# LSTM loop rotated by one time slot: forget sums moved beside the transposed gates in PSUM, one fused gate activation, and a multiply-reduce cell update

A Trainium2 kernel in raw Bass, reviewed for correctness before it was run.

## The reference

~~~python
import numpy as np
import jax
import jax.numpy as jnp
def _softmax(x, axis=-1):
    return jax.nn.softmax(x, axis=axis)
def _gelu(x):
    return jax.nn.gelu(x, approximate=True)
def _silu(x):
    return jax.nn.silu(x)
def _sigmoid(x):
    return jax.nn.sigmoid(x)
def _layernorm(x, axis=-1, eps=1e-05):
    m = jnp.mean(x, axis=axis, keepdims=True)
    v = jnp.var(x, axis=axis, keepdims=True)
    return (x - m) / jnp.sqrt(v + eps)
def _scatter_add(tgt, idx, src, axis=0):
    return tgt.at[idx].add(src)
def _segment_sum(src, seg, n):
    return jax.ops.segment_sum(src, seg, n)
kernel_name = 'mk_cond_resid_d2_seqx_r4_0dcb30'
def setup_inputs(seed: int=0):
    np.random.seed(seed)
    _w = jnp.asarray
    def _rec_inputs():
        import jax
        import jax.numpy as jnp
        _rk = jax.random.key(seed)
        x = -0.000125 + 0.9999 * jax.random.normal(jax.random.fold_in(_rk, 1), (2, 1024, 256), jnp.float32)
        _lenS = 1024 - jax.random.randint(jax.random.fold_in(_rk, 7), (2,), 0, max(1, 1024 // 4) + 1, jnp.int32)
        _lenS2 = 1024 - jax.random.randint(jax.random.fold_in(_rk, 8), (2,), 0, max(1, 1024 // 4) + 1, jnp.int32)
        cond_1024 = -0.00493535 + 1.00056 * jax.random.normal(jax.random.fold_in(_rk, 11), (2, 256), jnp.float32)
        return (x, cond_1024)
    x, cond_1024 = _rec_inputs()
    def _L0_cond_setup():
        import jax, jax.numpy as jnp
        import numpy as np
        N, T, D, H = (64, 128, 256, 256)
        def lstm_scan(x, h0, Wx, Wh, b):
            xW = jnp.einsum('ntd,dg->ntg', x, Wx) + b
            Hdim = h0.shape[1]
            c0 = jnp.zeros_like(h0)
            def step(carry, xw_t):
                prev_h, prev_c = carry
                a = xw_t + prev_h @ Wh
                i = jax.nn.sigmoid(a[:, :Hdim])
                f = jax.nn.sigmoid(a[:, Hdim:2 * Hdim])
                o = jax.nn.sigmoid(a[:, 2 * Hdim:3 * Hdim])
                g = jnp.tanh(a[:, 3 * Hdim:])
                next_c = f * prev_c + i * g
                next_h = o * jnp.tanh(next_c)
                return ((next_h, next_c), next_h)
            _, hs = jax.lax.scan(step, (h0, c0), jnp.swapaxes(xW, 0, 1))
            return jnp.swapaxes(hs, 0, 1)
        key = jax.random.key(seed)
        k1, k2, k3, k4 = jax.random.split(key, 4)
        x = jax.random.normal(k1, (N, T, D), dtype=jnp.float32)
        h0 = jax.random.normal(k2, (N, H), dtype=jnp.float32)
        Wx = jax.random.normal(k3, (D, 4 * H), dtype=jnp.float32) / np.sqrt(D)
        Wh = jax.random.normal(k4, (H, 4 * H), dtype=jnp.float32) / np.sqrt(H)
        b = jnp.zeros((4 * H,), dtype=jnp.float32)
        return {'x': x, 'h0': h0, 'Wx': Wx, 'Wh': Wh, 'b': b}
    _L0_cond_all = _L0_cond_setup()
    _L0_cond_in = {k: v for k, v in _L0_cond_all.items() if k in ('Wx', 'Wh', 'b')}
    del _L0_cond_all
    def _L1_cond_setup():
        import jax, jax.numpy as jnp
        import numpy as np
        IN_FEATURES = 256
        OUT_FEATURES = 256
        BATCH = 32
        SEQ = 256
        EPS = 1e-08
        key = jax.random.key(seed)
        k1, k2, k3 = jax.random.split(key, 3)
        Efou = jax.random.normal(k1, (BATCH, SEQ, IN_FEATURES), dtype=jnp.float32)
        y = jax.random.normal(k2, (BATCH, IN_FEATURES), dtype=jnp.float32)
        weight = jax.random.normal(k3, (IN_FEATURES, OUT_FEATURES), dtype=jnp.float32)
        return {'Efou': Efou, 'y': y, 'weight': weight}
    _L1_cond_all = _L1_cond_setup()
    _L1_cond_in = {k: v for k, v in _L1_cond_all.items() if k in ('weight',)}
    del _L1_cond_all
    return {'x': x, 'cond_1024': cond_1024, 'L0_cond_Wx': _L0_cond_in['Wx'], 'L0_cond_Wh': _L0_cond_in['Wh'], 'L0_cond_b': _L0_cond_in['b'], 'L1_cond_weight': _L1_cond_in['weight']}
def reference(x, cond_1024, L0_cond_Wx, L0_cond_Wh, L0_cond_b, L1_cond_weight):
    import jax
    import jax.numpy as jnp
    def _L0_cond_ref(x, h0, Wx, Wh, b):
        import jax, jax.numpy as jnp
        import numpy as np
        N, T, D, H = (64, 128, 256, 256)
        def lstm_scan(x, h0, Wx, Wh, b):
            xW = jnp.einsum('ntd,dg->ntg', x, Wx) + b
            Hdim = h0.shape[1]
            c0 = jnp.zeros_like(h0)
            def step(carry, xw_t):
                prev_h, prev_c = carry
                a = xw_t + prev_h @ Wh
                i = jax.nn.sigmoid(a[:, :Hdim])
                f = jax.nn.sigmoid(a[:, Hdim:2 * Hdim])
                o = jax.nn.sigmoid(a[:, 2 * Hdim:3 * Hdim])
                g = jnp.tanh(a[:, 3 * Hdim:])
                next_c = f * prev_c + i * g
                next_h = o * jnp.tanh(next_c)
                return ((next_h, next_c), next_h)
            _, hs = jax.lax.scan(step, (h0, c0), jnp.swapaxes(xW, 0, 1))
            return jnp.swapaxes(hs, 0, 1)
        return lstm_scan(x, h0, Wx, Wh, b)
    def _L1_cond_ref(Efou, y, weight):
        import jax, jax.numpy as jnp
        import numpy as np
        IN_FEATURES = 256
        OUT_FEATURES = 256
        BATCH = 32
        SEQ = 256
        EPS = 1e-08
        scale = 1.0 / np.sqrt(np.float32(weight.shape[0]))
        ys = y * scale
        d = jax.lax.rsqrt(jnp.einsum('bi,io->bo', ys * ys, weight * weight) + EPS)
        out = jnp.einsum('bsi,io->bso', Efou * ys[:, None, :], weight) * d[:, None, :]
        return out
    x = x + _L0_cond_ref(x, cond_1024, L0_cond_Wx, L0_cond_Wh, L0_cond_b)
    x = x + _L1_cond_ref(x, cond_1024, L1_cond_weight)
    return x
_drawn_inputs = setup_inputs
def setup_inputs(seed=0):
    import zlib
    import numpy as np
    out = dict(_drawn_inputs(seed))
    spreads = {'L0_cond_b': (0.0, 0.1)}
    factors = {}
    for name, (base, spread) in spreads.items():
        noise = np.random.default_rng([zlib.crc32(name.encode()), seed]).standard_normal(out[name].shape)
        drawn = base * np.exp(spread * noise) if base else spread * noise
        out[name] = jnp.asarray(drawn.astype(out[name].dtype))
    for name, factor in factors.items():
        out[name] = (out[name] * factor).astype(out[name].dtype)
    return out
~~~

## The kernel before

This version passed the check below.

~~~python
import concourse.bass as bass
from concourse import mybir
from contextlib import ExitStack
P = 128
EPS = 1e-8
F32 = mybir.dt.float32
ACT = mybir.ActivationFunctionType
ALU = mybir.AluOpType
def build(nc, xT_in, condT_in, Wx, Wh, bT, bC, w, outT):
    D, B, SEQ = xT_in.shape
    K = D // P
    G = 4
    Q = P // G
    I_, F_, O_, G_ = range(G)
    PAIR = 2
    TURNED = (I_, G_)
    STILL = (F_, O_)
    T = 4
    ROWS = T * B
    NBODY = SEQ // T
    SCAN = 3
    WARM = 32
    AT_X = 256
    NOUT = 512
    NCH = SEQ // NOUT
    ctx = ExitStack()
    with ctx:
        def sb(name, shape):
            return ctx.enter_context(nc.sbuf_tensor(name, shape, F32))
        def sem(name):
            return ctx.enter_context(nc.semaphore(name))
        wx_sb = sb("wx_sb", [P, K, G * D])
        wh_sb = sb("wh_sb", [P, K, G * D])
        bias_sb = sb("bias_sb", [P, PAIR * D])
        bias_col = sb("bias_col", [P, PAIR * K])
        picks = sb("picks", [P, Q])
        xh = sb("xh", [P, K, B, SEQ + T])
        xp = sb("xp", [P, K, ROWS])
        hst = sb("hst", [P, K, T * ROWS])
        parts = sb("parts", [P, K, 2 * B * SCAN])
        fgate = sb("fgate", [P, K, B])
        ogate = sb("ogate", [P, K, B])
        cell = sb("cell", [P, K, B * SCAN])
        zeros = sb("zeros", [P, P])
        tanhc = sb("tanhc", [P, K, B])
        warmed = sb("warmed", [P, 1])
        condT = sb("condT", [P, K, B])
        ysq = sb("ysq", [P, K, B])
        yscale = sb("yscale", [P, K, B])
        w_sb = sb("w_sb", [P, K, D])
        wsq = sb("wsq", [P, K, D])
        demod = sb("demod", [P, K, B])
        wmod = sb("wmod", [P, B, K, D])
        ores = sb("ores", [P, 2, NOUT])
        pA = [ctx.enter_context(nc.psum_tensor(f"pA{j}", [P, 512], F32)) for j in range(K)]
        pT = [ctx.enter_context(nc.psum_tensor(f"pT{j}", [P, 512], F32)) for j in range(K)]
        pS = ctx.enter_context(nc.psum_tensor("pS", [P, PAIR * K, 512], F32))
        pD, pX, pO = pS[:, 0, :], pT[0][:, AT_X:AT_X + PAIR * K * ROWS], pA
        x_begun, x_loaded, cond_loaded, w_loaded, wx_loaded, wh_loaded, bias_loaded = (sem(n) for n in (
            "x_begun", "x_loaded", "cond_loaded", "w_loaded", "wx_loaded", "wh_loaded", "bias_loaded"))
        out_written = [sem(f"out_written{n}") for n in range(2)]
        bias_zeroed, buffers_zeroed, operands_ready = (sem(n) for n in (
            "bias_zeroed", "buffers_zeroed", "operands_ready"))
        ys_ready, squares_ready, demod_summed, demod_added, demod_rooted, demod_ready, wmod_ready = (sem(n) for n in (
            "ys_ready", "squares_ready", "demod_summed", "demod_added", "demod_rooted", "demod_ready", "wmod_ready"))
        picks_zeroed, xp_ready, x_summed, zeros_ready, filled, xh_ready, layer_summed, result_ready = (sem(n) for n in (
            "picks_zeroed", "xp_ready", "x_summed", "zeros_ready", "filled", "xh_ready", "layer_summed", "result_ready"))
        sums_ready = [sem(f"sums_ready{j}") for j in range(K)]
        fsum_ready = [sem(f"fsum_ready{j}") for j in range(K)]
        osum_ready = [sem(f"osum_ready{j}") for j in range(K)]
        turned_ready = [sem(f"turned_ready{j}") for j in range(K)]
        fgate_ready = [sem(f"fgate_ready{j}") for j in range(K)]
        parts_ready = [sem(f"parts_ready{j}") for j in range(K)]
        x_carried = [sem(f"x_carried{n}") for n in range(PAIR)]
        cell_ready = [sem(f"cell_ready{j}") for j in range(K)]
        tanh_ready = [sem(f"tanh_ready{j}") for j in range(K)]
        h_ready = [sem(f"h_ready{j}") for j in range(K)]
        block = ctx.enter_context(nc.Block())
        XCUT = [0, 64, 384, 704, SEQ]
        UNITS = [(b, ch, o) for ch in range(NCH) for b in range(B) for o in range(K)]
        def two(of, c, j, step):
            return of.rearrange("p (g d) -> p g d", d=D)[:, ::step, j * P + c * Q:j * P + (c + 1) * Q]
        def tile(of, c, j, g):
            lo = g * D + j * P + c * Q
            return of[:, lo:lo + Q]
        def h_slot(t):
            return (ROWS + B) * t
        @block.sync
        def _(sp):
            sp.dma_start(wx_sb[:, :, :], Wx.rearrange("(k p) g -> p k g", p=P)).then_inc(wx_loaded, 16)
            for k in range(K):
                sp.dma_start(xh[:, k, :, 0:XCUT[1]], xT_in[k * P:(k + 1) * P, :, 0:XCUT[1]]).then_inc(x_begun, 16)
            sp.wait_ge(h_ready[0], 2 * T)
            for lo, hi in zip(XCUT[1:], XCUT[2:]):
                for k in range(K):
                    sp.dma_start(xh[:, k, :, lo:hi], xT_in[k * P:(k + 1) * P, :, lo:hi]).then_inc(x_loaded, 16)
            sp.dma_start(w_sb[:, :, :], w.rearrange("(k p) o -> p k o", p=P)).then_inc(w_loaded, 16)
            for n, (b, ch, o) in enumerate(UNITS):
                sp.wait_ge(result_ready, n + 1)
                sp.dma_start(outT[o * P:(o + 1) * P, b, ch * NOUT:(ch + 1) * NOUT], ores[:, n % 2, :]).then_inc(out_written[n % 2], 16)
            for n in range(2):
                sp.wait_ge(out_written[n], 16 * (len(UNITS) // 2))
        @block.gpsimd
        def _(pool):
            pool.memset(bias_sb[:, :], 0.0).then_inc(bias_zeroed, 1)
            pool.memset(xh[:, :, :, SEQ:SEQ + T], 0.0).then_inc(xh_ready, T)
            def spread(t):
                pool.tensor_copy(xp[:, :, :].rearrange("p k (t b) -> p k b t", b=B), xh[:, :, :, t]).then_inc(xp_ready, 1)
            pool.wait_ge(x_begun, 16 * K)
            spread(slice(0, T))
            def bodies(lo, hi, aside=None):
                with pool.Fori(lo, hi) as it:
                    pool.wait_ge(filled, it + 1)
                    spread(bass.ds(it * T + T, T))
                    for s in range(T):
                        for j in range(K):
                            pool.wait_ge(h_ready[j], it * T + (s + 2))
                        at = h_slot((s + 1) % T)
                        now = xh[:, :, :, bass.ds(it * T + s, 1)]
                        pool.tensor_tensor(now, now, hst[:, :, at:at + B].unsqueeze(3), ALU.add).then_inc(xh_ready, 1)
                        if s == 0 and aside is not None:
                            aside()
            def squares(k):
                pool.tensor_tensor(wsq[:, k, :], w_sb[:, k, :], w_sb[:, k, :], ALU.mult).then_inc(squares_ready, 1)
            def modulated(b, k):
                pool.tensor_tensor(wmod[:, b, k, :], w_sb[:, k, :], yscale[:, k, b:b + 1].broadcast_to([P, D]),
                                   ALU.mult).then_inc(wmod_ready, 1)
            EARLY = XCUT[1] // T - 2
            bodies(0, EARLY)
            pool.wait_ge(x_loaded, 16 * K * (len(XCUT) - 2))
            pool.wait_ge(w_loaded, 16)
            pool.wait_ge(ys_ready, 1)
            for k in range(K):
                bodies(EARLY + k, EARLY + k + 1, lambda: squares(k))
            for n in range(B * K):
                bodies(EARLY + K + n, EARLY + K + n + 1, lambda: modulated(n // K, n % K))
            bodies(EARLY + K + B * K, NBODY)
        @block.scalar
        def _(act):
            act.dma_start(wh_sb[:, :, :], Wh.rearrange("(k p) g -> p k g", p=P)).then_inc(wh_loaded, 16)
            act.dma_start(condT[:, :, :], condT_in.rearrange("p (k b) -> p k b", k=K)).then_inc(cond_loaded, 16)
            act.wait_ge(bias_zeroed, 1)
            for n, g in enumerate(TURNED):
                act.dma_start(bias_sb[0:1, n * D:(n + 1) * D], bT[:, g * D:(g + 1) * D]).then_inc(bias_loaded, 16)
            act.dma_start(bias_col[:, :], bC[:, F_ * K:(O_ + 1) * K]).then_inc(bias_loaded, 16)
            act.wait_ge(zeros_ready, 1)
            act.activation(warmed[:, :], zeros[:, 0:1], ACT.Sigmoid)
            with act.Fori(0, NBODY) as it:
                for t in range(T):
                    cols = slice(B * t, B * (t + 1))
                    for j in range(K):
                        act.wait_ge(fsum_ready[j], it * T + (t + 1))
                        act.activation(fgate[:, j, :], pS[:, j, cols], ACT.Sigmoid).then_inc(fgate_ready[j], 1)
                        act.wait_ge(turned_ready[j], it * T + (t + 1))
                        act.activation(parts[:, j, 2:12].rearrange("p (q r) -> p q r", q=PAIR)[:, :, 0:SCAN + 1:SCAN],
                                       pT[j][:, 0:PAIR * Q].rearrange("p (q r) -> p q r", q=PAIR)[:, :, cols],
                                       ACT.Sigmoid).then_inc(parts_ready[j], 1)
                    for j in range(K):
                        act.wait_ge(osum_ready[j], it * T + (t + 1))
                        act.activation(ogate[:, j, :], pS[:, K + j, cols], ACT.Sigmoid)
                        act.wait_ge(cell_ready[j], it * T + (t + 1))
                        act.activation(tanhc[:, j, :], cell[:, j, SCAN - 1::SCAN], ACT.Tanh, scale=2.0).then_inc(tanh_ready[j], 1)
            act.wait_ge(demod_added, 1)
            act.activation(demod[:, :, :], demod[:, :, :], ACT.Sqrt).then_inc(demod_rooted, 1)
        @block.tensor
        def _(pe):
            def fill_bias(j):
                for c in range(G):
                    last = pe.matmul(pA[j][c * Q:(c + 1) * Q, 0:PAIR * Q].rearrange("p (g u) -> p g u", u=Q), picks[:, :],
                                     two(bias_sb[:, :], c, j, 1), start=True, stop=False, skip_group_check=True)
                return last
            def fill_x(j, k):
                for c in range(G):
                    last = pe.matmul(pA[j][c * Q:c * Q + ROWS, 0:PAIR * Q].rearrange("p (g u) -> p g u", u=Q), xp[:, k, :],
                                     two(wx_sb[:, k, :], c, j, G_), start=False, stop=False, skip_group_check=True)
                return last
            def sum_x(n, k):
                for c in range(G):
                    last = pe.matmul(pX[c * Q:(c + 1) * Q, n * ROWS:(n + 1) * ROWS], tile(wx_sb[:, k, :], c, n % K, STILL[n // K]),
                                     xp[:, k, :], start=(k == 0), stop=(k == K - 1), skip_group_check=True)
                return last
            XSUMS = [(n, k) for n in range(PAIR * K) for k in range(K)]
            XSHARE = [XSUMS[0:3], XSUMS[3:6], XSUMS[6:8]]
            def turned(t, j, k):
                lo, M = ROWS * t, B * (t + 1)
                for c in range(G):
                    last = pe.matmul(pA[j][c * Q:c * Q + M, 0:PAIR * Q].rearrange("p (g u) -> p g u", u=Q), hst[:, k, lo:lo + M],
                                     two(wh_sb[:, k, :], c, j, G_), start=False, stop=True, skip_group_check=True)
                return last
            def still(t, g, j, k, cs=range(G)):
                n = STILL.index(g) * K + j
                for c in cs:
                    last = pe.matmul(pS[c * Q:(c + 1) * Q, n, B * t:B * (t + 1)], tile(wh_sb[:, k, :], c, j, g),
                                     hst[:, k, h_slot(t):h_slot(t) + B], start=False, stop=True, skip_group_check=True)
                return last
            def filler(start):
                pe.matmul(pA[0][0:Q, P:2 * P], picks[:, :], zeros[:, :], start=start, stop=True, skip_group_check=True)
            pe.wait_ge(zeros_ready, 1)
            pe.wait_ge(operands_ready, 1)
            for n in range(PAIR * K):
                for c in range(G):
                    pe.matmul(pS[c * Q:(c + 1) * Q, n, 0:ROWS], picks[:, :], zeros[:, 0:ROWS], start=True, stop=True)
            for _ in range(WARM):
                filler(True)
            pe.wait_ge(operands_ready, 3)
            for j in range(K):
                fill_bias(j)
            pe.wait_ge(xp_ready, 1)
            for n, k in XSUMS:
                last = sum_x(n, k)
            last.then_inc(x_summed, 1)
            for j in range(K):
                for k in range(K):
                    last = fill_x(j, k)
            last.then_inc(filled, 1)
            pe.wait_ge(operands_ready, 4)
            with pe.Fori(0, NBODY) as it:
                for t in range(T):
                    pe.wait_ge(h_ready[0], it * T + (t + 1))
                    turned(t, 0, 0)
                    turned(t, 1, 0)
                    if t == 0:
                        pe.wait_ge(x_carried[0], it + 1)
                    still(t, F_, 0, 0)
                    pe.wait_ge(h_ready[1], it * T + (t + 1))
                    turned(t, 0, 1).then_inc(sums_ready[0], 1)
                    still(t, F_, 0, 1).then_inc(fsum_ready[0], 1)
                    still(t, F_, 1, 0)
                    turned(t, 1, 1).then_inc(sums_ready[1], 1)
                    still(t, F_, 1, 1).then_inc(fsum_ready[1], 1)
                    if t == 0:
                        pe.wait_ge(x_carried[1], it + 1)
                    for j in range(K):
                        still(t, O_, j, 0)
                        still(t, O_, j, 1).then_inc(osum_ready[j], 1)
                    if t < T - 1:
                        if t == 0:
                            pe.wait_ge(xp_ready, it + 2)
                        pe.wait_ge(parts_ready[0], it * (2 * T) + 2 * (t + 1))
                        for n, k in XSHARE[t]:
                            last = sum_x(n, k)
                        if t == T - 2:
                            last.then_inc(x_summed, 1)
                    else:
                        pe.wait_ge(turned_ready[1], it * T + T)
                        for j in range(K):
                            fill_bias(j)
                        for j in range(K):
                            for k in range(K):
                                last = fill_x(j, k)
                        last.then_inc(filled, 1)
                        pe.wait_ge(xh_ready, it * T + (2 * T - 1))
            pe.wait_ge(squares_ready, K)
            pe.wait_ge(x_carried[0], NBODY + 1)
            for o in range(K):
                for k in range(K):
                    last = pe.matmul(pD[:, o * B:(o + 1) * B], wsq[:, k, o * P:(o + 1) * P], ysq[:, k, :],
                                     start=(k == 0), stop=(k == K - 1))
            last.then_inc(demod_summed, 1)
            pe.wait_ge(wmod_ready, B * K)
            pe.wait_ge(xh_ready, T + SEQ)
            for n, (b, ch, o) in enumerate(UNITS):
                if n >= 2:
                    pe.wait_ge(result_ready, n - 1)
                for k in range(K):
                    last = pe.matmul(pO[n % 2][:, :], wmod[:, b, k, o * P:(o + 1) * P],
                                     xh[:, k, b, ch * NOUT:(ch + 1) * NOUT], start=(k == 0), stop=(k == K - 1))
                last.then_inc(layer_summed, 1)
        @block.vector
        def _(dve):
            dve.memset(picks[:, :], 0.0).then_inc(picks_zeroed, 1)
            dve.memset(zeros[:, :], 0.0).then_inc(zeros_ready, 1)
            dve.wait_ge(picks_zeroed, 1)
            dve.memset(picks[0:1, 0:ROWS], 1.0).then_inc(operands_ready, 1)
            dve.memset(parts[:, :, :], 0.0).then_inc(buffers_zeroed, 1)
            dve.memset(cell[:, :, :], 0.0).then_inc(buffers_zeroed, 1)
            dve.memset(hst[:, :, :], 0.0).then_inc(buffers_zeroed, 1)
            dve.wait_ge(buffers_zeroed, 3)
            dve.memset(parts[:, :, 1:B * SCAN:SCAN], 1.0)
            dve.memset(parts[:, :, B * SCAN:2 * B * SCAN:SCAN], -0.5)
            dve.wait_ge(cond_loaded, 16)
            dve.tensor_scalar(yscale[:, :, :], condT[:, :, :], 1.0 / D ** 0.5, None, ALU.mult).then_inc(ys_ready, 1)
            dve.wait_ge(ys_ready, 1)
            dve.tensor_tensor(ysq[:, :, :], yscale[:, :, :], yscale[:, :, :], ALU.mult)
            g_cols = slice(G_ * D, (G_ + 1) * D)
            dve.wait_ge(bias_loaded, 16 * 3)
            dve.tensor_scalar(bias_sb[0:1, D:PAIR * D], bias_sb[0:1, D:PAIR * D], 2.0, None, ALU.mult).then_inc(operands_ready, 1)
            dve.wait_ge(wx_loaded, 16)
            dve.tensor_scalar(wx_sb[:, :, g_cols], wx_sb[:, :, g_cols], 2.0, None, ALU.mult).then_inc(operands_ready, 1)
            dve.wait_ge(wh_loaded, 16)
            dve.tensor_scalar(wh_sb[:, :, g_cols], wh_sb[:, :, g_cols], 2.0, None, ALU.mult).then_inc(operands_ready, 1)
            for j in range(K):
                dve.tensor_copy(hst[:, j, 0:B], condT[:, j, :]).then_inc(h_ready[j], 1)
            def carry_x(n):
                at = n * K * ROWS
                dve.tensor_tensor(pS[:, n * K:(n + 1) * K, 0:ROWS], pX[:, at:at + K * ROWS].rearrange("p (j r) -> p j r", r=ROWS),
                                  bias_col[:, n * K:(n + 1) * K].unsqueeze(2).broadcast_to([P, K, ROWS]),
                                  ALU.add).then_inc(x_carried[n], 1)
            dve.wait_ge(x_summed, 1)
            for n in range(PAIR):
                carry_x(n)
            with dve.Fori(0, NBODY) as it:
                for t in range(T):
                    for j in range(K):
                        dve.wait_ge(sums_ready[j], it * T + (t + 1))
                        dve.transpose(pT[j][:, 0:PAIR * Q], pA[j][:, 0:PAIR * Q]).then_inc(turned_ready[j], 1)
                    for j in range(K):
                        dve.wait_ge(fgate_ready[j], it * T + (t + 1))
                        dve.tensor_tensor(parts[:, j, 8::SCAN], fgate[:, j, :], cell[:, j, SCAN - 1::SCAN], ALU.mult).then_inc(parts_ready[j], 1)
                        dve.wait_ge(parts_ready[j], it * (2 * T) + 2 * (t + 1))
                        dve.tensor_tensor_scan(cell[:, j, :], parts[:, j, 0:B * SCAN], parts[:, j, B * SCAN:2 * B * SCAN], 0.0,
                                               ALU.mult, ALU.add).then_inc(cell_ready[j], 1)
                    if t == T - 1:
                        dve.wait_ge(x_summed, it + 2)
                        carry_x(0)
                    at = h_slot((t + 1) % T)
                    for j in range(K):
                        dve.wait_ge(tanh_ready[j], it * T + (t + 1))
                        dve.tensor_tensor(hst[:, j, at:at + B], tanhc[:, j, :], ogate[:, j, :], ALU.mult).then_inc(h_ready[j], 1)
                    if t == T - 1:
                        carry_x(1)
            dve.wait_ge(demod_summed, 1)
            dve.tensor_scalar(demod[:, :, :], pD[:, 0:K * B].rearrange("p (o b) -> p o b", o=K), EPS, None,
                              ALU.add).then_inc(demod_added, 1)
            dve.wait_ge(demod_rooted, 1)
            dve.reciprocal(demod[:, :, :], demod[:, :, :]).then_inc(demod_ready, 1)
            dve.wait_ge(demod_ready, 1)
            for n, (b, ch, o) in enumerate(UNITS):
                dve.wait_ge(layer_summed, n + 1)
                if n >= 2:
                    dve.wait_ge(out_written[n % 2], 16 * (n // 2))
                dve.scalar_tensor_tensor(out=ores[:, n % 2, :], in0=pO[n % 2][:, :], scalar=demod[:, o, b:b + 1],
                                         in1=xh[:, o, b, ch * NOUT:(ch + 1) * NOUT], op0=ALU.mult,
                                         op1=ALU.add).then_inc(result_ready, 1)
def kernel(**inputs):
    import numpy as _np
    import concourse.bacc as _bacc
    from concourse import mybir as _mybir
    from concourse.bass_utils import run_bass_kernel_spmd as _run
    x = _np.asarray(inputs["x"])
    b, seq, d = x.shape
    laid = {
        "xT": _np.ascontiguousarray(x.transpose(2, 0, 1)),
        "condT": _np.ascontiguousarray(_np.asarray(inputs["cond_1024"]).T.reshape(d // 128, 128, b).transpose(1, 0, 2).reshape(128, -1)),
        "Wx": _np.ascontiguousarray(inputs["L0_cond_Wx"]),
        "Wh": _np.ascontiguousarray(inputs["L0_cond_Wh"]),
        "bT": _np.ascontiguousarray(_np.asarray(inputs["L0_cond_b"]).reshape(1, 4 * d)),
        "bC": _np.ascontiguousarray(_np.asarray(inputs["L0_cond_b"]).reshape(4 * d // 128, 128).T),
        "w": _np.ascontiguousarray(inputs["L1_cond_weight"]),
    }
    nc = _bacc.Bacc("TRN2", target_bir_lowering=False, num_devices=1)
    arrays, args = {}, []
    for name, a in laid.items():
        arrays[f"in_{name}_dram"] = a
        args.append(nc.dram_tensor(f"in_{name}_dram", a.shape, _mybir.dt.from_np(a.dtype), kind="ExternalInput").ap())
    args.append(nc.dram_tensor("outT_dram", (d, b, seq), _mybir.dt.float32, kind="ExternalOutput").ap())
    build(nc, *args)
    r = _run(nc, [arrays], core_ids=[0])
    return _np.ascontiguousarray(r.results[0]["outT_dram"].transpose(1, 2, 0))
~~~

## The change

The change shortens the serial chain of each LSTM step. The forget-gate sums now share one PSUM tensor with the transposed input and candidate gates, so a single sigmoid per half writes all three into a packed `gates` record. One `tensor_tensor_reduce` per batch row then forms the new cell in place, replacing the multiply and scan. Time slots are rotated by one and `xh` is shifted one column, so the refill of `pA` and the carry of the x sums fall in the middle of the body instead of at the loop edge.

~~~diff
--- before.py
+++ after.py
@@ -17,9 +17,10 @@
     STILL = (F_, O_)
     T = 4
     ROWS = T * B
     NBODY = SEQ // T
-    SCAN = 3
+    CELL = 8
+    AT_I, AT_F, AT_G, AT_HALF, AT_C = 0, 1, 2, 4, 5
     WARM = 32
     AT_X = 256
     NOUT = 512
     NCH = SEQ // NOUT
@@ -33,15 +34,14 @@
         wh_sb = sb("wh_sb", [P, K, G * D])
         bias_sb = sb("bias_sb", [P, PAIR * D])
         bias_col = sb("bias_col", [P, PAIR * K])
         picks = sb("picks", [P, Q])
-        xh = sb("xh", [P, K, B, SEQ + T])
+        xh = sb("xh", [P, K, B, SEQ + 2 * T])
         xp = sb("xp", [P, K, ROWS])
         hst = sb("hst", [P, K, T * ROWS])
-        parts = sb("parts", [P, K, 2 * B * SCAN])
-        fgate = sb("fgate", [P, K, B])
+        gates = sb("gates", [P, K, B, CELL])
+        junk = sb("junk", [P, K, B, G])
         ogate = sb("ogate", [P, K, B])
-        cell = sb("cell", [P, K, B * SCAN])
         zeros = sb("zeros", [P, P])
         tanhc = sb("tanhc", [P, K, B])
         warmed = sb("warmed", [P, 1])
         condT = sb("condT", [P, K, B])
@@ -52,10 +52,12 @@
         demod = sb("demod", [P, K, B])
         wmod = sb("wmod", [P, B, K, D])
         ores = sb("ores", [P, 2, NOUT])
         pA = [ctx.enter_context(nc.psum_tensor(f"pA{j}", [P, 512], F32)) for j in range(K)]
-        pT = [ctx.enter_context(nc.psum_tensor(f"pT{j}", [P, 512], F32)) for j in range(K)]
-        pS = ctx.enter_context(nc.psum_tensor("pS", [P, PAIR * K, 512], F32))
+        pB = ctx.enter_context(nc.psum_tensor("pB", [P, PAIR, K, 512], F32))
+        pS = ctx.enter_context(nc.psum_tensor("pS", [P, K, 512], F32))
+        pT = [pB[:, 0, j, :] for j in range(K)]
+        sums = [pB[:, 1, j, :] for j in range(K)] + [pS[:, j, :] for j in range(K)]
         pD, pX, pO = pS[:, 0, :], pT[0][:, AT_X:AT_X + PAIR * K * ROWS], pA
         x_begun, x_loaded, cond_loaded, w_loaded, wx_loaded, wh_loaded, bias_loaded = (sem(n) for n in (
             "x_begun", "x_loaded", "cond_loaded", "w_loaded", "wx_loaded", "wh_loaded", "bias_loaded"))
         out_written = [sem(f"out_written{n}") for n in range(2)]
@@ -65,13 +67,12 @@
             "ys_ready", "squares_ready", "demod_summed", "demod_added", "demod_rooted", "demod_ready", "wmod_ready"))
         picks_zeroed, xp_ready, x_summed, zeros_ready, filled, xh_ready, layer_summed, result_ready = (sem(n) for n in (
             "picks_zeroed", "xp_ready", "x_summed", "zeros_ready", "filled", "xh_ready", "layer_summed", "result_ready"))
         sums_ready = [sem(f"sums_ready{j}") for j in range(K)]
-        fsum_ready = [sem(f"fsum_ready{j}") for j in range(K)]
         osum_ready = [sem(f"osum_ready{j}") for j in range(K)]
-        turned_ready = [sem(f"turned_ready{j}") for j in range(K)]
-        fgate_ready = [sem(f"fgate_ready{j}") for j in range(K)]
-        parts_ready = [sem(f"parts_ready{j}") for j in range(K)]
+        turned_and_fsum_ready = [sem(f"turned_and_fsum_ready{j}") for j in range(K)]
+        gates_ready = [sem(f"gates_ready{j}") for j in range(K)]
+        x_edged = sem("x_edged")
         x_carried = [sem(f"x_carried{n}") for n in range(PAIR)]
         cell_ready = [sem(f"cell_ready{j}") for j in range(K)]
         tanh_ready = [sem(f"tanh_ready{j}") for j in range(K)]
         h_ready = [sem(f"h_ready{j}") for j in range(K)]
@@ -88,13 +89,13 @@
         @block.sync
         def _(sp):
             sp.dma_start(wx_sb[:, :, :], Wx.rearrange("(k p) g -> p k g", p=P)).then_inc(wx_loaded, 16)
             for k in range(K):
-                sp.dma_start(xh[:, k, :, 0:XCUT[1]], xT_in[k * P:(k + 1) * P, :, 0:XCUT[1]]).then_inc(x_begun, 16)
+                sp.dma_start(xh[:, k, :, 1:1 + XCUT[1]], xT_in[k * P:(k + 1) * P, :, 0:XCUT[1]]).then_inc(x_begun, 16)
             sp.wait_ge(h_ready[0], 2 * T)
             for lo, hi in zip(XCUT[1:], XCUT[2:]):
                 for k in range(K):
-                    sp.dma_start(xh[:, k, :, lo:hi], xT_in[k * P:(k + 1) * P, :, lo:hi]).then_inc(x_loaded, 16)
+                    sp.dma_start(xh[:, k, :, 1 + lo:1 + hi], xT_in[k * P:(k + 1) * P, :, lo:hi]).then_inc(x_loaded, 16)
             sp.dma_start(w_sb[:, :, :], w.rearrange("(k p) o -> p k o", p=P)).then_inc(w_loaded, 16)
             for n, (b, ch, o) in enumerate(UNITS):
                 sp.wait_ge(result_ready, n + 1)
                 sp.dma_start(outT[o * P:(o + 1) * P, b, ch * NOUT:(ch + 1) * NOUT], ores[:, n % 2, :]).then_inc(out_written[n % 2], 16)
@@ -102,31 +103,35 @@
                 sp.wait_ge(out_written[n], 16 * (len(UNITS) // 2))
         @block.gpsimd
         def _(pool):
             pool.memset(bias_sb[:, :], 0.0).then_inc(bias_zeroed, 1)
-            pool.memset(xh[:, :, :, SEQ:SEQ + T], 0.0).then_inc(xh_ready, T)
+            pool.memset(xh[:, :, :, 0:1], 0.0).then_inc(x_edged, 1)
+            pool.memset(xh[:, :, :, 1 + SEQ:SEQ + 2 * T], 0.0).then_inc(xh_ready, T)
             def spread(t):
                 pool.tensor_copy(xp[:, :, :].rearrange("p k (t b) -> p k b t", b=B), xh[:, :, :, t]).then_inc(xp_ready, 1)
+            pool.wait_ge(x_edged, 1)
             pool.wait_ge(x_begun, 16 * K)
             spread(slice(0, T))
+            pool.wait_ge(filled, 1)
+            spread(slice(T, 2 * T))
             def bodies(lo, hi, aside=None):
                 with pool.Fori(lo, hi) as it:
-                    pool.wait_ge(filled, it + 1)
-                    spread(bass.ds(it * T + T, T))
                     for s in range(T):
                         for j in range(K):
                             pool.wait_ge(h_ready[j], it * T + (s + 2))
-                        at = h_slot((s + 1) % T)
-                        now = xh[:, :, :, bass.ds(it * T + s, 1)]
+                        at = h_slot((s + 2) % T)
+                        now = xh[:, :, :, bass.ds(it * T + (s + 1), 1)]
                         pool.tensor_tensor(now, now, hst[:, :, at:at + B].unsqueeze(3), ALU.add).then_inc(xh_ready, 1)
-                        if s == 0 and aside is not None:
-                            aside()
+                    pool.wait_ge(filled, it + 2)
+                    spread(bass.ds(it * T + 2 * T, T))
+                    if aside is not None:
+                        aside()
             def squares(k):
                 pool.tensor_tensor(wsq[:, k, :], w_sb[:, k, :], w_sb[:, k, :], ALU.mult).then_inc(squares_ready, 1)
             def modulated(b, k):
                 pool.tensor_tensor(wmod[:, b, k, :], w_sb[:, k, :], yscale[:, k, b:b + 1].broadcast_to([P, D]),
                                    ALU.mult).then_inc(wmod_ready, 1)
-            EARLY = XCUT[1] // T - 2
+            EARLY = XCUT[1] // T - 3
             bodies(0, EARLY)
             pool.wait_ge(x_loaded, 16 * K * (len(XCUT) - 2))
             pool.wait_ge(w_loaded, 16)
             pool.wait_ge(ys_ready, 1)
@@ -145,22 +150,21 @@
             act.dma_start(bias_col[:, :], bC[:, F_ * K:(O_ + 1) * K]).then_inc(bias_loaded, 16)
             act.wait_ge(zeros_ready, 1)
             act.activation(warmed[:, :], zeros[:, 0:1], ACT.Sigmoid)
             with act.Fori(0, NBODY) as it:
-                for t in range(T):
+                for s in range(T):
+                    t = (s + 1) % T
                     cols = slice(B * t, B * (t + 1))
                     for j in range(K):
-                        act.wait_ge(fsum_ready[j], it * T + (t + 1))
-                        act.activation(fgate[:, j, :], pS[:, j, cols], ACT.Sigmoid).then_inc(fgate_ready[j], 1)
-                        act.wait_ge(turned_ready[j], it * T + (t + 1))
-                        act.activation(parts[:, j, 2:12].rearrange("p (q r) -> p q r", q=PAIR)[:, :, 0:SCAN + 1:SCAN],
-                                       pT[j][:, 0:PAIR * Q].rearrange("p (q r) -> p q r", q=PAIR)[:, :, cols],
-                                       ACT.Sigmoid).then_inc(parts_ready[j], 1)
-                    for j in range(K):
-                        act.wait_ge(osum_ready[j], it * T + (t + 1))
-                        act.activation(ogate[:, j, :], pS[:, K + j, cols], ACT.Sigmoid)
-                        act.wait_ge(cell_ready[j], it * T + (t + 1))
-                        act.activation(tanhc[:, j, :], cell[:, j, SCAN - 1::SCAN], ACT.Tanh, scale=2.0).then_inc(tanh_ready[j], 1)
+                        act.wait_ge(turned_and_fsum_ready[j], it * (2 * T) + 2 * (s + 1))
+                        act.activation(gates[:, j, :, 0:2 * PAIR].rearrange("p b (q a) -> p a q b", a=PAIR),
+                                       pB[:, :, j, 0:PAIR * Q].rearrange("p a (q r) -> p a q r", q=PAIR)[:, :, :, cols],
+                                       ACT.Sigmoid).then_inc(gates_ready[j], 1)
+                    for j in range(K):
+                        act.wait_ge(osum_ready[j], it * T + (s + 1))
+                        act.activation(ogate[:, j, :], sums[K + j][:, cols], ACT.Sigmoid)
+                        act.wait_ge(cell_ready[j], it * T + (s + 1))
+                        act.activation(tanhc[:, j, :], gates[:, j, :, AT_C], ACT.Tanh, scale=2.0).then_inc(tanh_ready[j], 1)
             act.wait_ge(demod_added, 1)
             act.activation(demod[:, :, :], demod[:, :, :], ACT.Sqrt).then_inc(demod_rooted, 1)
         @block.tensor
         def _(pe):
@@ -179,28 +183,33 @@
                     last = pe.matmul(pX[c * Q:(c + 1) * Q, n * ROWS:(n + 1) * ROWS], tile(wx_sb[:, k, :], c, n % K, STILL[n // K]),
                                      xp[:, k, :], start=(k == 0), stop=(k == K - 1), skip_group_check=True)
                 return last
             XSUMS = [(n, k) for n in range(PAIR * K) for k in range(K)]
-            XSHARE = [XSUMS[0:3], XSUMS[3:6], XSUMS[6:8]]
             def turned(t, j, k):
                 lo, M = ROWS * t, B * (t + 1)
                 for c in range(G):
                     last = pe.matmul(pA[j][c * Q:c * Q + M, 0:PAIR * Q].rearrange("p (g u) -> p g u", u=Q), hst[:, k, lo:lo + M],
                                      two(wh_sb[:, k, :], c, j, G_), start=False, stop=True, skip_group_check=True)
+                return last
+            def turned_one(t, j, k, n):
+                lo, M = ROWS * t, B * (t + 1)
+                for c in range(G):
+                    last = pe.matmul(pA[j][c * Q:c * Q + M, n * Q:(n + 1) * Q], hst[:, k, lo:lo + M],
+                                     tile(wh_sb[:, k, :], c, j, TURNED[n]), start=False, stop=True, skip_group_check=True)
                 return last
             def still(t, g, j, k, cs=range(G)):
                 n = STILL.index(g) * K + j
                 for c in cs:
-                    last = pe.matmul(pS[c * Q:(c + 1) * Q, n, B * t:B * (t + 1)], tile(wh_sb[:, k, :], c, j, g),
+                    last = pe.matmul(sums[n][c * Q:(c + 1) * Q, B * t:B * (t + 1)], tile(wh_sb[:, k, :], c, j, g),
                                      hst[:, k, h_slot(t):h_slot(t) + B], start=False, stop=True, skip_group_check=True)
                 return last
             def filler(start):
                 pe.matmul(pA[0][0:Q, P:2 * P], picks[:, :], zeros[:, :], start=start, stop=True, skip_group_check=True)
             pe.wait_ge(zeros_ready, 1)
             pe.wait_ge(operands_ready, 1)
             for n in range(PAIR * K):
                 for c in range(G):
-                    pe.matmul(pS[c * Q:(c + 1) * Q, n, 0:ROWS], picks[:, :], zeros[:, 0:ROWS], start=True, stop=True)
+                    pe.matmul(sums[n][c * Q:(c + 1) * Q, 0:PAIR * Q], picks[:, :], zeros[:, 0:PAIR * Q], start=True, stop=True)
             for _ in range(WARM):
                 filler(True)
             pe.wait_ge(operands_ready, 3)
             for j in range(K):
@@ -213,44 +222,50 @@
                 for k in range(K):
                     last = fill_x(j, k)
             last.then_inc(filled, 1)
             pe.wait_ge(operands_ready, 4)
+            for n in range(PAIR):
+                pe.wait_ge(x_carried[n], 1)
             with pe.Fori(0, NBODY) as it:
-                for t in range(T):
-                    pe.wait_ge(h_ready[0], it * T + (t + 1))
+                for s in range(T):
+                    t = (s + 1) % T
+                    pe.wait_ge(h_ready[0], it * T + (s + 1))
                     turned(t, 0, 0)
-                    turned(t, 1, 0)
+                    turned_one(t, 1, 0, 0)
+                    pe.wait_ge(h_ready[1], it * T + (s + 1))
+                    turned(t, 0, 1).then_inc(sums_ready[0], 1)
+                    turned_one(t, 1, 0, 1)
+                    turned(t, 1, 1).then_inc(sums_ready[1], 1)
                     if t == 0:
-                        pe.wait_ge(x_carried[0], it + 1)
-                    still(t, F_, 0, 0)
-                    pe.wait_ge(h_ready[1], it * T + (t + 1))
-                    turned(t, 0, 1).then_inc(sums_ready[0], 1)
-                    still(t, F_, 0, 1).then_inc(fsum_ready[0], 1)
-                    still(t, F_, 1, 0)
-                    turned(t, 1, 1).then_inc(sums_ready[1], 1)
-                    still(t, F_, 1, 1).then_inc(fsum_ready[1], 1)
+                        pe.wait_ge(x_carried[0], it + 2)
+                    for j in range(K):
+                        still(t, F_, j, 0)
+                        still(t, F_, j, 1).then_inc(turned_and_fsum_ready[j], 1)
                     if t == 0:
-                        pe.wait_ge(x_carried[1], it + 1)
+                        pe.wait_ge(x_carried[1], it + 2)
                     for j in range(K):
                         still(t, O_, j, 0)
                         still(t, O_, j, 1).then_inc(osum_ready[j], 1)
-                    if t < T - 1:
-                        if t == 0:
+                    if s < PAIR:
+                        if s == 0:
                             pe.wait_ge(xp_ready, it + 2)
-                        pe.wait_ge(parts_ready[0], it * (2 * T) + 2 * (t + 1))
-                        for n, k in XSHARE[t]:
+                        pe.wait_ge(gates_ready[0], it * T + (s + 1))
+                        for n, k in XSUMS[s * len(XSUMS) // PAIR:(s + 1) * len(XSUMS) // PAIR]:
                             last = sum_x(n, k)
-                        if t == T - 2:
+                        if s == PAIR - 1:
                             last.then_inc(x_summed, 1)
-                    else:
-                        pe.wait_ge(turned_ready[1], it * T + T)
+                    elif t == T - 1:
+                        pe.wait_ge(gates_ready[1], it * T + (s + 1))
                         for j in range(K):
                             fill_bias(j)
                         for j in range(K):
                             for k in range(K):
                                 last = fill_x(j, k)
                         last.then_inc(filled, 1)
+                    else:
                         pe.wait_ge(xh_ready, it * T + (2 * T - 1))
+                        pe.wait_ge(gates_ready[0], it * T + (s + 1))
+                        filler(False)
             pe.wait_ge(squares_ready, K)
             pe.wait_ge(x_carried[0], NBODY + 1)
             for o in range(K):
                 for k in range(K):
@@ -263,22 +278,20 @@
                 if n >= 2:
                     pe.wait_ge(result_ready, n - 1)
                 for k in range(K):
                     last = pe.matmul(pO[n % 2][:, :], wmod[:, b, k, o * P:(o + 1) * P],
-                                     xh[:, k, b, ch * NOUT:(ch + 1) * NOUT], start=(k == 0), stop=(k == K - 1))
+                                     xh[:, k, b, 1 + ch * NOUT:1 + (ch + 1) * NOUT], start=(k == 0), stop=(k == K - 1))
                 last.then_inc(layer_summed, 1)
         @block.vector
         def _(dve):
             dve.memset(picks[:, :], 0.0).then_inc(picks_zeroed, 1)
             dve.memset(zeros[:, :], 0.0).then_inc(zeros_ready, 1)
             dve.wait_ge(picks_zeroed, 1)
             dve.memset(picks[0:1, 0:ROWS], 1.0).then_inc(operands_ready, 1)
-            dve.memset(parts[:, :, :], 0.0).then_inc(buffers_zeroed, 1)
-            dve.memset(cell[:, :, :], 0.0).then_inc(buffers_zeroed, 1)
+            dve.memset(gates[:, :, :, :], 0.0).then_inc(buffers_zeroed, 1)
             dve.memset(hst[:, :, :], 0.0).then_inc(buffers_zeroed, 1)
-            dve.wait_ge(buffers_zeroed, 3)
-            dve.memset(parts[:, :, 1:B * SCAN:SCAN], 1.0)
-            dve.memset(parts[:, :, B * SCAN:2 * B * SCAN:SCAN], -0.5)
+            dve.wait_ge(buffers_zeroed, 2)
+            dve.memset(gates[:, :, :, AT_HALF:AT_HALF + 1], -0.5)
             dve.wait_ge(cond_loaded, 16)
             dve.tensor_scalar(yscale[:, :, :], condT[:, :, :], 1.0 / D ** 0.5, None, ALU.mult).then_inc(ys_ready, 1)
             dve.wait_ge(ys_ready, 1)
             dve.tensor_tensor(ysq[:, :, :], yscale[:, :, :], yscale[:, :, :], ALU.mult)
@@ -289,34 +302,39 @@
             dve.tensor_scalar(wx_sb[:, :, g_cols], wx_sb[:, :, g_cols], 2.0, None, ALU.mult).then_inc(operands_ready, 1)
             dve.wait_ge(wh_loaded, 16)
             dve.tensor_scalar(wh_sb[:, :, g_cols], wh_sb[:, :, g_cols], 2.0, None, ALU.mult).then_inc(operands_ready, 1)
             for j in range(K):
-                dve.tensor_copy(hst[:, j, 0:B], condT[:, j, :]).then_inc(h_ready[j], 1)
+                dve.tensor_copy(hst[:, j, h_slot(1):h_slot(1) + B], condT[:, j, :]).then_inc(h_ready[j], 1)
             def carry_x(n):
                 at = n * K * ROWS
-                dve.tensor_tensor(pS[:, n * K:(n + 1) * K, 0:ROWS], pX[:, at:at + K * ROWS].rearrange("p (j r) -> p j r", r=ROWS),
+                into = pS if n else pB[:, 1, :, :]
+                dve.tensor_tensor(into[:, :, 0:ROWS], pX[:, at:at + K * ROWS].rearrange("p (j r) -> p j r", r=ROWS),
                                   bias_col[:, n * K:(n + 1) * K].unsqueeze(2).broadcast_to([P, K, ROWS]),
                                   ALU.add).then_inc(x_carried[n], 1)
             dve.wait_ge(x_summed, 1)
             for n in range(PAIR):
                 carry_x(n)
             with dve.Fori(0, NBODY) as it:
-                for t in range(T):
-                    for j in range(K):
-                        dve.wait_ge(sums_ready[j], it * T + (t + 1))
-                        dve.transpose(pT[j][:, 0:PAIR * Q], pA[j][:, 0:PAIR * Q]).then_inc(turned_ready[j], 1)
-                    for j in range(K):
-                        dve.wait_ge(fgate_ready[j], it * T + (t + 1))
-                        dve.tensor_tensor(parts[:, j, 8::SCAN], fgate[:, j, :], cell[:, j, SCAN - 1::SCAN], ALU.mult).then_inc(parts_ready[j], 1)
-                        dve.wait_ge(parts_ready[j], it * (2 * T) + 2 * (t + 1))
-                        dve.tensor_tensor_scan(cell[:, j, :], parts[:, j, 0:B * SCAN], parts[:, j, B * SCAN:2 * B * SCAN], 0.0,
-                                               ALU.mult, ALU.add).then_inc(cell_ready[j], 1)
+                for s in range(T):
+                    t = (s + 1) % T
+                    for j in range(K):
+                        dve.wait_ge(sums_ready[j], it * T + (s + 1))
+                        dve.transpose(pT[j][:, 0:PAIR * Q], pA[j][:, 0:PAIR * Q]).then_inc(turned_and_fsum_ready[j], 1)
+                    for j in range(K):
+                        dve.wait_ge(gates_ready[j], it * T + (s + 1))
+                        for b in range(B):
+                            cell = dve.tensor_tensor_reduce(
+                                out=junk[:, j, b, :], in0=gates[:, j, b, AT_I:AT_F + 1].unsqueeze(2).broadcast_to([P, 2, 2]),
+                                in1=gates[:, j, b, AT_G:AT_G + 6].rearrange("p (a c) -> p a c", a=2)[:, :, ::2],
+                                scale=1.0, scalar=0.0, op0=ALU.mult, op1=ALU.add,
+                                accum_out=gates[:, j, b, AT_C:AT_C + 1])
+                        cell.then_inc(cell_ready[j], 1)
                     if t == T - 1:
                         dve.wait_ge(x_summed, it + 2)
                         carry_x(0)
                     at = h_slot((t + 1) % T)
                     for j in range(K):
-                        dve.wait_ge(tanh_ready[j], it * T + (t + 1))
+                        dve.wait_ge(tanh_ready[j], it * T + (s + 1))
                         dve.tensor_tensor(hst[:, j, at:at + B], tanhc[:, j, :], ogate[:, j, :], ALU.mult).then_inc(h_ready[j], 1)
                     if t == T - 1:
                         carry_x(1)
             dve.wait_ge(demod_summed, 1)
@@ -329,9 +347,9 @@
                 dve.wait_ge(layer_summed, n + 1)
                 if n >= 2:
                     dve.wait_ge(out_written[n % 2], 16 * (n // 2))
                 dve.scalar_tensor_tensor(out=ores[:, n % 2, :], in0=pO[n % 2][:, :], scalar=demod[:, o, b:b + 1],
-                                         in1=xh[:, o, b, ch * NOUT:(ch + 1) * NOUT], op0=ALU.mult,
+                                         in1=xh[:, o, b, 1 + ch * NOUT:1 + (ch + 1) * NOUT], op0=ALU.mult,
                                          op1=ALU.add).then_inc(result_ready, 1)
 def kernel(**inputs):
     import numpy as _np
     import concourse.bacc as _bacc
~~~

## The check

The check is the build for the chip, then a run in the instruction-level simulator with its race detector on. The run must end, and the outputs must be finite and agree with the reference within bounds. The ways it can end:

A. it passes
B. a data race: two accesses to the same memory (SBUF, PSUM or DRAM) that nothing orders, a PSUM bank conflict among them
C. a semaphore race: a wait that different increments can meet, or an increment or clear that is not ordered with a wait and can change what the wait sees
D. deadlock or hang: instructions wait on each other for ever, whether the build finds the cycle, the simulator stops, or the run times out
E. NaN or inf turns up in an output or on the way
F. wrong values: finite, but they differ from the reference by more than the check allows
G. a read of memory that was never written or still holds another tile's data, or an access out of bounds
H. the build refuses the kernel: no space, an operand or instruction that the hardware rules do not allow, or a check of the builder such as low-precision accumulation
I. the chip stops the program with an error

## The review, before the run

**Rotation and x columns: safe.**
- Step n = 4·it+s uses slot t=(s+1)%4 and column n+1, which holds x[n].
- h0 goes to `h_slot(1)`, which matches the first t.
- The highest spread reads columns 1028..1031 of 1032. Column 0 and columns 1025..1031 are zeroed.
- `EARLY`=13, so spreads before the `x_loaded` wait stop at column 59. Columns 1..64 are already loaded.

**Counts: safe.**
- `filled` is 1 before the loop and it+2 after the refill at s=2. The pool waits for it+2.
- `xp_ready` is 2 before the loop and it+3 after each body. PE waits for it+2.
- `x_summed` reaches it+2 at s=1 and DVE takes it at s=2. `x_carried` then reaches it+2, which PE awaits at t==0.
- `turned_and_fsum_ready[j]` gets one increment from PE and one from DVE per step. Neither engine can run a step ahead, because the next step needs `h_ready`, which follows this wait. The old `parts_ready` was shared in the same way.

**hst reuse: safe.** The pool's reads at s=0..2 are covered by `xh_ready, it*T + (2*T - 1)`. The read at s=3 is covered by the next body's `xp_ready` wait.

**Cell arithmetic: safe.** The packed indices are I=0, F=1, G=2, a filler sigmoid(0)=3, -0.5 at 4, C at 5 and zero at 7. `in1` selects 2, 4, 5, 7, so the sum is I·G − I/2 + F·C, which is half the true cell. `scale=2.0` in the tanh restores it. The extra PSUM columns 32:64 are written by the widened zeroing matmul.

**Build risk.** `junk[:, j, b, :]` is [P,4] while its inputs are [P,2,2]. Element counts agree, but a strict shape check could object. PSUM still totals eight banks.

**PSUM banks inside the loop: safe.**
- `sum_x` writes the `pT[0]` bank after `gates_ready[0]`, so the transpose and the ACT read are over.
- `carry_x(0)` comes after both `gates_ready` waits.
- `carry_x(1)` comes after both `tanh_ready` waits, so ACT's `ogate` reads are done.
- `fill_bias` waits for `gates_ready[1]`, after both transposes.
- `filler(False)` waits for `gates_ready[0]` and leaves the written bits of columns 0:64 alone.

**Least trusted place: the exit from the PE loop into the demodulation matmuls.** `pD` is still `pS[:, 0, :]`, but that bank has changed owner. Before, it held the forget sums of half 0. The guard `pe.wait_ge(x_carried[0], NBODY + 1)` then proved that the last forget read was over. Now `sums[K + j]` is `pS[:, j, :]`, so `pS[:, 0, :]` holds the output-gate sums of half 0.

The last step is body 255, s=3, t=0. ACT runs `act.activation(ogate[:, j, :], sums[K + j][:, cols], ACT.Sigmoid)` on `pS[:, 0, 0:2]`. This comes after both gate activations of that step.

PE's waits after issuing those output sums are these:
- `xh_ready` ≥ 1027, which covers only step s=2.
- `gates_ready[0]` ≥ 1024, which ACT raises before it reaches `ogate`.
- `squares_ready`, which is long past.
- `x_carried[0]` ≥ 257, which is 1+256 and was already reached at s=2 of body 255.

PE then writes `pD[:, o * B:(o + 1) * B]`, columns 0:4 of the same bank, with `start=True`. None of these waits follows ACT's last `ogate` read. `pe.wait_ge(xh_ready, T + SEQ)` would imply it, but it comes after the `pD` matmuls.

The two accesses share bytes 0:2 and the bank, on different engines. The Trainium skill's PSUM page says that a PE write and an ACT read on one bank and quadrant must be ordered. ACT still has the half-1 gate activation ahead of `ogate`, while PE has only one filler matmul, so the overlap is likely in time too. Inside the loop `h_ready` closes this gap; after the last step nothing does.

Chances: A 6%, B 80%, C 2%, D 2%, E 1%, F 3%, G 1%, H 5%, I 0%.

Forecast: B

## The result

The version failed with a data race.

~~~text
PsumBankConflict: PSUM bank conflict (core 0): PE WRITE(pS) and the earlier Activation READ(pS) both use PSUM bank 6, partitions 0-31, and nothing orders them: the earlier instruction is Activation instruction #6147 and engine PE is only synchronized with Activation instructions through #6145. Two engines may not access one 2048-byte PSUM bank within the same 32-partition quadrant at the same time, reads included and whether or not their bytes overlap (here partitions 0-127 on Activation and 0-127 on PE): the bank is one single-ported RAM per partition and the hardware does not arbitrate. On trn2 the NEFF runs to completion and NRT reports TRAINIUM_NC_ERROR_TYPE_PSUM_COLLISION (NRT_EXEC_COMPLETED_WITH_ERR, code 1004), a colliding read can return corrupted data and a colliding Activation or DVE write is mostly dropped; measured for every pairing of a PE write, an Activation read or write and a DVE read or write in one block, clean across quadrants and across banks. Order the two with a semaphore wait, or put them on different banks. (neuron-cc's scheduler fences such pairs, in a pass concourse does not run; Tile serializes the accesses to each PSUM bank.)
Prior Instruction I-416 : ACT Activation wait:S[osum_ready0]>=R[Activation_tmp_413] out=[dt.float32@ogate_set:[[4, 128], [1, 2]]] in=[dt.float32@pS_set:[[1024, 128], [1, 2]], 0, 1, 0] func=ActivationFunctionType.Sigmoid 
Current Instruction I-844 :  PE Matmult wait:S[x_carried0]>=257 out=[dt.float32@pS_set:[[1024, 128], [1, 2]]] in=[dt.float32@ysq_set:[[4, 128], [1, 2]], dt.float32@wsq_set:[[512, 128], [1, 128]]] start_tensor_calc=True stop_tensor_calc=False tile_size=(128, 128) tile_position=(0, 0) 
~~~

## The repair

A later version passed the same check. Against the failing version:

~~~diff
--- before.py
+++ after.py
@@ -53,10 +53,10 @@
         wmod = sb("wmod", [P, B, K, D])
         ores = sb("ores", [P, 2, NOUT])
         pA = [ctx.enter_context(nc.psum_tensor(f"pA{j}", [P, 512], F32)) for j in range(K)]
-        pB = ctx.enter_context(nc.psum_tensor("pB", [P, PAIR, K, 512], F32))
+        pB = ctx.enter_context(nc.psum_tensor("pB", [P, K, PAIR, 512], F32))
         pS = ctx.enter_context(nc.psum_tensor("pS", [P, K, 512], F32))
-        pT = [pB[:, 0, j, :] for j in range(K)]
-        sums = [pB[:, 1, j, :] for j in range(K)] + [pS[:, j, :] for j in range(K)]
+        pT = [pB[:, j, 0, :] for j in range(K)]
+        sums = [pB[:, j, 1, :] for j in range(K)] + [pS[:, j, :] for j in range(K)]
         pD, pX, pO = pS[:, 0, :], pT[0][:, AT_X:AT_X + PAIR * K * ROWS], pA
         x_begun, x_loaded, cond_loaded, w_loaded, wx_loaded, wh_loaded, bias_loaded = (sem(n) for n in (
             "x_begun", "x_loaded", "cond_loaded", "w_loaded", "wx_loaded", "wh_loaded", "bias_loaded"))
@@ -157,7 +157,7 @@
                     for j in range(K):
                         act.wait_ge(turned_and_fsum_ready[j], it * (2 * T) + 2 * (s + 1))
                         act.activation(gates[:, j, :, 0:2 * PAIR].rearrange("p b (q a) -> p a q b", a=PAIR),
-                                       pB[:, :, j, 0:PAIR * Q].rearrange("p a (q r) -> p a q r", q=PAIR)[:, :, :, cols],
+                                       pB[:, j, :, 0:PAIR * Q].rearrange("p a (q r) -> p a q r", q=PAIR)[:, :, :, cols],
                                        ACT.Sigmoid).then_inc(gates_ready[j], 1)
                     for j in range(K):
                         act.wait_ge(osum_ready[j], it * T + (s + 1))
@@ -266,7 +266,8 @@
                         pe.wait_ge(gates_ready[0], it * T + (s + 1))
                         filler(False)
             pe.wait_ge(squares_ready, K)
-            pe.wait_ge(x_carried[0], NBODY + 1)
+            pe.wait_ge(x_carried[1], NBODY + 1)
+            pe.wait_ge(h_ready[0], SEQ + 1)
             for o in range(K):
                 for k in range(K):
                     last = pe.matmul(pD[:, o * B:(o + 1) * B], wsq[:, k, o * P:(o + 1) * P], ysq[:, k, :],
@@ -306,7 +307,7 @@
                 dve.tensor_copy(hst[:, j, h_slot(1):h_slot(1) + B], condT[:, j, :]).then_inc(h_ready[j], 1)
             def carry_x(n):
                 at = n * K * ROWS
-                into = pS if n else pB[:, 1, :, :]
+                into = pS if n else pB[:, :, 1, :]
                 dve.tensor_tensor(into[:, :, 0:ROWS], pX[:, at:at + K * ROWS].rearrange("p (j r) -> p j r", r=ROWS),
                                   bias_col[:, n * K:(n + 1) * K].unsqueeze(2).broadcast_to([P, K, ROWS]),
                                   ALU.add).then_inc(x_carried[n], 1)
~~~

## Which parts matter

Each of these was run through the same check:

- only the part of the repair at lines 56 to 59 (from `pB = ctx.enter_context(nc.psum_tensor("pB", [P, PAIR, K, 512], F32))`) of the failing version: failed with a data race ("PsumBankConflict: PSUM bank conflict (core 0): Activation READ(pB) and the earlier DVE WRITE(pB) both use PSUM bank 4, partitions 0-31, and nothing orders them: the earlier instruction is DVE instruction #17 and engine Activation is only synchronized with DVE instructions through #16. Two engines may not access one 2048-byte PSUM bank within the same 32-partition quadrant at the same time, reads included and whether or not their bytes overlap (here partitions 0-127 on DVE and 0-127 on Activation): the bank is one single-ported RAM per partition and the h")
- only the part of the repair at lines 160 to 160 (from `pB[:, :, j, 0:PAIR * Q].rearrange("p a (q r) -> p a q r", q=PAIR)[:, :`) of the failing version: failed with a data race ("PsumBankConflict: PSUM bank conflict (core 0): Activation READ(pB) and the earlier DVE WRITE(pB) both use PSUM bank 3, partitions 0-31, and nothing orders them: the earlier instruction is DVE instruction #17 and engine Activation is only synchronized with DVE instructions through #16. Two engines may not access one 2048-byte PSUM bank within the same 32-partition quadrant at the same time, reads included and whether or not their bytes overlap (here partitions 0-127 on DVE and 0-127 on Activation): the bank is one single-ported RAM per partition and the h")
- only the part of the repair at lines 269 to 269 (from `pe.wait_ge(x_carried[0], NBODY + 1)`) of the failing version: passed the check
- only the part of the repair at lines 309 to 309 (from `into = pS if n else pB[:, 1, :, :]`) of the failing version: failed with a data race, as before

## Why

**The fault.** In the failing version the demodulation sums keep their old place, `pD` = `pS[:, 0, :]`, but that bank has a new owner. `sums` now puts the forget sums in `pB` and the output-gate sums in `pS[:, j, :]`. The bank that `pD` borrows after the loop therefore holds the output sums of half 0. The guard in front of `pD` stayed as it was: `pe.wait_ge(x_carried[0], NBODY + 1)`.

Before the change the bank held the forget sums of half 0. DVE issued the final `carry_x(0)` only after waiting for both halves' gate activations of the last step, so the old guard covered the last forget read. After the change two things break this. The bank is read later in the step, by `act.activation(ogate[:, j, :], sums[K + j][:, cols], ACT.Sigmoid)`. The final `carry_x(0)` has also moved one step earlier, to s=2 of body 255, because t == T-1 now falls there.

**Order of events in the last step (body 255, s=3, t=0).**
1. PE waits for `x_carried[0]` at it + 2 = 257 and issues the forget sums, then waits for `x_carried[1]` at 257 and issues the output sums.
2. PE waits for `xh_ready` at 1027, which covers the steps through s=2, and for `gates_ready[0]` at 1024. It issues one filler and leaves the loop.
3. `squares_ready` and `x_carried[0]` ≥ 257 are already met, so PE writes `pD[:, 0:2]`.
4. ACT, after the half-0 gates, still has the half-1 gates and then the `ogate` read of `pS[:, 0, 0:2]`.

The message fits this count. Counting from one, ACT has five `dma_start`s, one warming activation and 1024 × 6 loop activations, 6150 up to the end of the loop. In the last step #6145 is the half-0 gates, #6146 the half-1 gates and #6147 the half-0 `ogate`. PE is synchronized through #6145, which is exactly `gates_ready[0]`. The PE instruction named carries `wait:S[x_carried0]>=257` and is the first `pD` matmul. `pA` takes banks 0–1 and `pB` banks 2–5, so bank 6 is `pS[:, 0, :]`.

**The repair.** The runs decide: the part at line 269 alone passes. It replaces the old wait by `pe.wait_ge(x_carried[1], NBODY + 1)` and `pe.wait_ge(h_ready[0], SEQ + 1)`. The second is the effective one by the code. `h_ready[0]` starts at 1 and rises once per step, so 1025 is the last step's h. DVE makes that h after `tanh_ready[0]`, and ACT raises `tanh_ready[0]` after the half-0 `ogate`. This is a real ordering, so it cures the fault. The `x_carried[1]` wait repeats one that PE already met inside the loop at s=3. Neither line was run without the other.

The other hunks only swap the K and PAIR axes of `pB`, and have nothing to do with this race. Two of them alone create a new conflict because the views disagree. With lines 56–59 alone, ACT's old view for half 0 spans `pT[0]` and `pT[1]`. It then meets DVE #17, which by count is the first step's half-1 transpose, on bank 4. With line 160 alone the same happens on bank 3. Line 309 alone fails as before.

**Not settled.** No run shows whether the failing version's output values would have been wrong, since the check stopped at the conflict.

## On a chip

Yes, it can do harm. The Trainium skill's PSUM page says that a TensorE write overlapping a ScalarE read in one bank and quadrant raises a collision error and can corrupt the read. By the code the two also share columns 0:2, so a `pD` matmul that lands first would replace the last step's output-gate sum; whether they meet in time on silicon was not run.

## The review in hindsight

The forecast was right, and so were the place, the bank and the two instructions. The deciding step was to ask who owns `pS[:, 0, :]` now: "Before, it held the forget sums of half 0." The review then listed every PE wait between the last output sums and `pD`, three of the four with their values, and found that none follows ACT's `ogate` read. Its statement that `gates_ready[0]` comes before `ogate` on ACT is what the tool reports as synchronized through #6145 against a read at #6147.

It also noticed that the `xh_ready, T + SEQ` wait would have implied the order but stands after the `pD` matmuls. The places it called safe (the rotation, the shared `turned_and_fsum_ready`, the in-loop bank reuse) stay in the repaired version, which passes. So does the `junk` shape that it held open as a build risk. One slip of wording shows: the "bytes 0:2" that it says the two accesses share are columns 0:2.

## What to carry to other kernels

When a change moves data between PSUM banks, look up every alias of those banks, code after the loop included, and ask again whether the old guard covers the new last reader. When a loop is rotated, recompute in which step each guarding semaphore reaches its final value, because a wait with an unchanged number may now be met a step earlier. Check the loop exit separately: an order that the next trip's waits supply inside the loop is missing after the last trip unless the code after the loop supplies it.
